# Degree column sums in the setup stage of a fused graph-layer and expert kernel, with the projection schedule around them

A Trainium2 kernel in raw Bass, reviewed for correctness before it was run.

## The reference

~~~python
import numpy as np
import jax
import jax.numpy as jnp
def _softmax(x, axis=-1):
    return jax.nn.softmax(x, axis=axis)
def _gelu(x):
    return jax.nn.gelu(x, approximate=True)
def _silu(x):
    return jax.nn.silu(x)
def _sigmoid(x):
    return jax.nn.sigmoid(x)
def _layernorm(x, axis=-1, eps=1e-05):
    m = jnp.mean(x, axis=axis, keepdims=True)
    v = jnp.var(x, axis=axis, keepdims=True)
    return (x - m) / jnp.sqrt(v + eps)
def _scatter_add(tgt, idx, src, axis=0):
    return tgt.at[idx].add(src)
def _segment_sum(src, seg, n):
    return jax.ops.segment_sum(src, seg, n)
kernel_name = 'mk_adj_ffn_d1_adj_r2_8a59fe'
def setup_inputs(seed: int=0):
    np.random.seed(seed)
    _w = jnp.asarray
    def _rec_inputs():
        import jax
        import jax.numpy as jnp
        _gk = jax.random.key(seed)
        x = 7.22e-05 + 1 * jax.random.normal(jax.random.fold_in(_gk, 1), (8, 2048, 128), jnp.float32)
        _w = (1.0 + jnp.arange(2048, dtype=jnp.float32)) ** (-0.5)
        _w = _w / _w.mean()
        _pij = jnp.clip(0.00390625 * _w[:, None] * _w[None, :], 0.0, 1.0)
        _a = jax.random.uniform(jax.random.fold_in(_gk, 2), (2048, 2048)) < _pij
        _a = jnp.logical_or(_a, jnp.swapaxes(_a, -1, -2))
        _a = jnp.logical_or(_a, jnp.eye(2048, dtype=bool))
        _af = _a.astype(jnp.float32)
        _af = _af * jax.random.uniform(jax.random.fold_in(_gk, 3), (2048, 2048), jnp.float32, 0.05, 0.119748)
        adj = _af
        return (x, adj)
    x, adj = _rec_inputs()
    def _L0_gnn_setup():
        import jax, jax.numpy as jnp
        import numpy as np
        B, N, F_IN, F_OUT = (8, 2048, 128, 128)
        key = jax.random.key(seed)
        k1, k2, k3 = jax.random.split(key, 3)
        H = jax.random.normal(k1, (B, N, F_IN), dtype=jnp.float32)
        W = jax.random.normal(k2, (F_IN, F_OUT), dtype=jnp.float32) * (1.0 / np.sqrt(F_IN))
        A = jax.random.normal(k3, (N, N), dtype=jnp.float32) * (1.414 * np.sqrt(2.0 / (N + N)))
        return {'H': H, 'W': W, 'A': A}
    _L0_gnn_all = _L0_gnn_setup()
    _L0_gnn_in = {k: v for k, v in _L0_gnn_all.items() if k in ('W',)}
    del _L0_gnn_all
    def _L0_ffn_setup():
        import jax, jax.numpy as jnp
        import numpy as np
        NUM_EXPERTS = 8
        TOP_K = 2
        B, S, D = (8, 4096, 128)
        def _moe(tokens, router_w, w1, b1, w2, b2):
            N = tokens.shape[0]
            E = router_w.shape[0]
            logits = tokens.astype(jnp.float32) @ router_w.astype(jnp.float32).T
            probs = jax.nn.softmax(logits, axis=-1)
            rw, re = jax.lax.top_k(probs, TOP_K)
            if TOP_K > 1:
                rw = rw / jnp.maximum(rw.sum(-1, keepdims=True), 1e-12)
            rw = rw.astype(tokens.dtype)
            combine = jnp.zeros((N, E), tokens.dtype).at[jnp.arange(N)[:, None], re].set(rw)
            out = tokens
            for e in range(E):
                h = jax.nn.gelu(tokens @ w1[e] + b1[e], approximate=False)
                y = h @ w2[e] + b2[e]
                out = out + combine[:, e:e + 1] * y
            return out
        key = jax.random.key(seed)
        ks = jax.random.split(key, 4)
        scale = 1.0 / np.sqrt(D).astype(np.float32)
        return {'input_embeddings': jax.random.normal(ks[0], (B, S, D), jnp.float32), 'router_w': jax.random.normal(ks[1], (NUM_EXPERTS, D), jnp.float32) * scale, 'w1': jax.random.normal(ks[2], (NUM_EXPERTS, D, D), jnp.float32) * scale, 'b1': jnp.zeros((NUM_EXPERTS, D), jnp.float32), 'w2': jax.random.normal(ks[3], (NUM_EXPERTS, D, D), jnp.float32) * scale, 'b2': jnp.zeros((NUM_EXPERTS, D), jnp.float32)}
    _L0_ffn_all = _L0_ffn_setup()
    _L0_ffn_in = {k: v for k, v in _L0_ffn_all.items() if k in ('router_w', 'w1', 'b1', 'w2', 'b2')}
    del _L0_ffn_all
    return {'x': x, 'adj': adj, 'L0_gnn_W': _L0_gnn_in['W'], 'L0_ffn_router_w': _L0_ffn_in['router_w'], 'L0_ffn_w1': _L0_ffn_in['w1'], 'L0_ffn_b1': _L0_ffn_in['b1'], 'L0_ffn_w2': _L0_ffn_in['w2'], 'L0_ffn_b2': _L0_ffn_in['b2']}
def reference(x, adj, L0_gnn_W, L0_ffn_router_w, L0_ffn_w1, L0_ffn_b1, L0_ffn_w2, L0_ffn_b2):
    import jax
    import jax.numpy as jnp
    def _L0_gnn_ref(H, W, A):
        import jax, jax.numpy as jnp
        import numpy as np
        B, N, F_IN, F_OUT = (8, 2048, 128, 128)
        HW = jnp.einsum('bnf,fo->bno', H, W)
        A_norm = jax.nn.relu((A + A.T) * 0.5)
        D = jnp.sum(A_norm, axis=1)
        D_safe = jnp.where(D > 0, D, 1.0)
        d_inv_sqrt = jnp.where(D > 0, D_safe ** (-0.5), 0.0)
        DAD = d_inv_sqrt[:, None] * A_norm * d_inv_sqrt[None, :]
        L_norm = jnp.eye(N, dtype=H.dtype) - DAD
        out = jnp.einsum('nm,bmo->bno', L_norm, HW)
        return jax.nn.relu(out)
    def _L0_ffn_ref(input_embeddings, router_w, w1, b1, w2, b2):
        import jax, jax.numpy as jnp
        import numpy as np
        NUM_EXPERTS = 8
        TOP_K = 2
        B, S, D = (8, 4096, 128)
        def _moe(tokens, router_w, w1, b1, w2, b2):
            N = tokens.shape[0]
            E = router_w.shape[0]
            logits = tokens.astype(jnp.float32) @ router_w.astype(jnp.float32).T
            probs = jax.nn.softmax(logits, axis=-1)
            rw, re = jax.lax.top_k(probs, TOP_K)
            if TOP_K > 1:
                rw = rw / jnp.maximum(rw.sum(-1, keepdims=True), 1e-12)
            rw = rw.astype(tokens.dtype)
            combine = jnp.zeros((N, E), tokens.dtype).at[jnp.arange(N)[:, None], re].set(rw)
            out = tokens
            for e in range(E):
                h = jax.nn.gelu(tokens @ w1[e] + b1[e], approximate=False)
                y = h @ w2[e] + b2[e]
                out = out + combine[:, e:e + 1] * y
            return out
        b, s, d = input_embeddings.shape
        tokens = input_embeddings.reshape(b * s, d)
        return _moe(tokens, router_w, w1, b1, w2, b2).reshape(b, s, d)
    x = x + _L0_gnn_ref(_layernorm(x, axis=-1), L0_gnn_W, adj)
    x = x + _L0_ffn_ref(_layernorm(x, axis=-1), L0_ffn_router_w, L0_ffn_w1, L0_ffn_b1, L0_ffn_w2, L0_ffn_b2)
    return x
_drawn_inputs = setup_inputs
def setup_inputs(seed=0):
    import zlib
    import numpy as np
    out = dict(_drawn_inputs(seed))
    spreads = {'L0_ffn_b1': (0.0, 0.354), 'L0_ffn_b2': (0.0, 0.1)}
    factors = {}
    for name, (base, spread) in spreads.items():
        noise = np.random.default_rng([zlib.crc32(name.encode()), seed]).standard_normal(out[name].shape)
        drawn = base * np.exp(spread * noise) if base else spread * noise
        out[name] = jnp.asarray(drawn.astype(out[name].dtype))
    for name, factor in factors.items():
        out[name] = (out[name] * factor).astype(out[name].dtype)
    return out
~~~

## The kernel before

This version deadlocked:

~~~text
DeadlockException: Deadlock detected!
simulate(): machine quiescent with 47 timeline(s) still parked — deadlock:
  core 0 I-1761: parked on DeviceAcquire { device: Engine { engine: PE, component: WAIT_STAGE }, role: OTHER, parts: DeviceParts { mask: 65535, mode: 0 } }
  core 0 I-1761: parked on SemWait { wait: SyncWait { sync_type: semaphore, id: 146, ant_name: Some("hw_kept"), wait_mode: sem_ge_imm, wait_value: Some(10), wait_reg: None }, receive_overhead_ns: 29 }
  core 0 I-1762: parked on DeviceAcquire { device: Engine { engine: PE, component: WAIT_STAGE }, role: OTHER, parts: DeviceParts { mask: 65535, mode: 0 } }
  core 0 I-1763: parked on DeviceAcquire { device: Engine { engine: PE, component: WAIT_STAGE }, role: OTHER, parts: DeviceParts { mask: 65535, mode: 0 } }
  core 0 I-1764: parked on DeviceAcquire { device: Engine { engine: PE, component: WAIT_STAGE }, role: OTHER, parts: DeviceParts { mask: 65535, mode: 0 } }
  core 0 I-1767: parked on DeviceAcquire { device: Engine { engine: PE, component: WAIT_STAGE }, role: OTHER, parts: DeviceParts { mask: 65535, mode: 0 } }
  core 0 I-261: parked on SemWait { wait: SyncWait { sync_type: semaphore, id: 120, ant_name: Some("summed"), wait_mode: sem_ge_imm, wait_value: Some(32), wait_reg: None }, receive_overhead_ns: 0 }
  core 0 I-5440: parked on DeviceAcquire { device: Engine { engine: Activation, component: WAIT_STAGE }, role: OTHER, parts: DeviceParts { mask: 65535, mode: 0 } }
[cut]
~~~

Parts that the change does not touch are left out, as marked.

~~~python
import concourse.bass as bass
from concourse import mybir
from contextlib import ExitStack
FP32 = mybir.dt.float32
FP32R = mybir.dt.float32r
ALU = mybir.AluOpType
ACT = mybir.ActivationFunctionType
AX = mybir.AxisListType
P = 128
class Plan:
    pass
def wait(eng, semaphore, n):
    if not isinstance(n, int) or n > 0:
        eng.wait_ge(semaphore, n)
def block(m, k):
    return 16 * k + m if k < 8 else 16 * m + k - 120
def gnn_moe_kernel(nc, x, adj, gnn_w, router_w, w1, b1, w2, b2, out):
    B, N, D = x.shape
    E = router_w.shape[0]
    MB = N // P
    CW = 512
    Q = CW // P
    U = 2 * MB
# ... lines 24 to 28 left out
    v.s_dram = nc.dram_tensor("s_scratch", (MB, P, 2, MB, P), FP32, kind="Internal").ap()
    v.z_dram = nc.dram_tensor("z_scratch", (U, P, 2, CW), FP32, kind="Internal").ap()
    v.c_dram = nc.dram_tensor("c_scratch", (U, 3 * E, CW), FP32, kind="Internal").ap()
    v.res_dram = nc.dram_tensor("res_scratch", (U, P, CW), FP32, kind="Internal").ap()
# ... lines 33 to 35 left out
    with ctx:
# ... lines 37 to 47 left out
        def sem(name):
            return ctx.enter_context(nc.semaphore(name))
        v.banks = [ctx.enter_context(nc.psum_tensor(f"bank{i}", [P, 512], FP32)) for i in range(8)]
# ... lines 51 to 119 left out
        T = v.T = 4 * Q
# ... lines 121 to 158 left out
        R = v.R = 4
# ... lines 160 to 192 left out
def project_program(nc, sem, v):
    Q, CW, MB = v.Q, v.CW, v.MB
    BANK = [3 if k in (0, 2, 4, 6) else 6 if k in (12, 14) else 5 for k in range(v.U)]
# ... lines 196 to 209 left out
    KEPT_RAW = pr.KEPT_RAW = 4
# ... lines 211 to 215 left out
    SLOT = [k % 4 if k < 12 else (0, 1, 5, 4)[k - 12] if k < MB else k % 2 for k in range(v.U)]
# ... lines 217 to 326 left out
def stage_program(nc, sem, v):
    MB, Q = v.MB, v.Q
# ... lines 329 to 345 left out
    FIRST = [(0, 0), (0, 1), (0, None), (1, None), (1, 0), (1, 1), (0, 2), (1, 2), (0, 3), (1, 3)]
# ... lines 347 to 391 left out
    def high_group(act, u, g):
        G = turn_index(u, g)
# ... lines 394 to 397 left out
    def low_group(dve, u, g):
        G = turn_index(u, g)
# ... lines 400 to 408 left out
def setup_stage(nc, sem, v):
    E, MB, CW, Q, N = v.E, v.MB, v.CW, v.Q, v.N
# ... lines 411 to 427 left out
    ROWS = list(range(MB - 1, -1, -1))
    SET = [r % 3 if r < 8 else 3 + (r - 8) % 6 for r in range(MB)]
    HALVES = [(2, 0), (2, 1), (0, 0), (0, 1), (1, 0), (1, 1)]
    FREED_BY = [None, None, None, 0, 1, 2, 3, 4, 5, 5, 6, 6, 7, 7, 8, 9]
    low = low + [v.low[i][:, h * N // 2:(h + 1) * N // 2] for i, h in HALVES]
    up = up + [v.up[i][:, h * MB // 2:h * MB // 2 + MB // 2 - 1, :] for i, h in HALVES]
    PARTS = [(8, 16), (0, 8)]
    STEPS = 5
    LAST = 9
    ROWS_APART = 12
    JOBS = [2, 2, 2, 2, 0, 0, 0, 1, 1, 1, 1, 0, 0, 0, 0, 0]
    EARLY = sum(JOBS)
    job_first = [sum(JOBS[:r]) for r in range(MB + 1)]
    def ps_a(n):
        return v.banks[(0, 1, 6)[n % 3] if n < 36 else (1, 6)[n % 2]]
    v.acc_free = 34
    ps_d = [v.banks[7], v.banks[7]]
    def n_groups(j):
        return j // Q + 1
    first_group = [sum(n_groups(j) for j in ROWS[:r]) for r in range(MB + 1)]
    v.all_groups = first_group[MB]
    v.until_tenth = first_group[11]
    def until_row(j):
        return first_group[MB - j]
    def part_of(n):
        return [a <= n < b for a, b in PARTS].index(True)
    v.deg_steps_until = lambda n: STEPS * part_of(n) + STEPS
    pr = v.pr = project_program(nc, sem, v)
    st = v.st = stage_program(nc, sem, v)
    def jobs(r):
        return range(job_first[r], job_first[r + 1]) if 0 <= r < MB else range(0)
    def row_part(j, a, b):
        if a < 8:
            return s_tri[:, 16 * a + j:16 * (b - 1) + j + 1:16, :]
        return s_tri[:, 16 * j + a - 120:16 * j + b - 120, :]
    def sync(sp):
        for r, j in enumerate(ROWS):
            s = SET[r]
            for k in jobs(r):
                pr.load(sp, k)
            if r >= 3:
                sp.wait_ge(summed, first_group[FREED_BY[r] + 1])
            sp.dma_start(low[s][:, 0:(j + 1) * P], v.adj[j * P:(j + 1) * P, 0:(j + 1) * P]).then_inc(low_in[s], 16)
            if j:
                sp.dma_start(up[s][:, 0:j, :],
                             v.adj[0:j * P, j * P:(j + 1) * P].rearrange("(i p) n -> p i n", p=P)).then_inc(up_in[s], 16)
        for k in range(EARLY, MB):
            pr.load(sp, k)
    def gpsimd(pool):
        pool.memset(ident[:, :], 0.0).then_inc(consts_made, 1)
        pool.memset(v.one_col[:, :], 1.0).then_inc(consts_made, 1)
        pool.memset(v.mean_of[:, :], 1.0 / P).then_inc(consts_made, 1)
        pool.memset(v.neg_half[:, :], -0.5).then_inc(consts_made, 1)
        pool.memset(v.col_sum[:, MB - 1, :], 0.0).then_inc(consts_made, 1)
        for e in range(E):
            pool.memset(v.rev_iota[:, :, e:e + 1], float(E - e)).then_inc(consts_made, 1)
        pool.wait_ge(consts_made, 5 + E)
        pool.affine_select(out=ident[:, :], in_=ident[:, :], compare_op=ALU.not_equal, fill=1.0,
                           base=0, pattern=[[-1, P]], channel_multiplier=1).then_inc(consts_made, 1)
        def add_columns(j):
            pool.wait_ge(relued, until_row(j))
            wait(pool, col_added, 14 - j)
            for a, b in ((0, min(j, 8)), (8, j)):
                if b > a:
                    into = v.col_sum[:, a:b, :]
                    held = row_part(MB - 1, a, b) if j == MB - 2 else into
                    last = pool.tensor_tensor(out=into, in0=held, in1=row_part(j, a, b), op=ALU.add)
            last.then_inc(col_added, 1)
        def root(p):
            a, b = PARTS[p]
            pool.wait_ge(deg_step, STEPS * p + 4)
            pool.tensor_tensor(out=v.d_inv[:, a:b], in0=v.deg_safe[:, a:b], in1=v.neg_half[:, a:b],
                               op=ALU.pow).then_inc(d_ready, 1)
        for r, j in enumerate(ROWS):
            if r < 4:
                pr.invert(pool, jobs(r))
            for k in jobs(r - 1):
                if k < pr.KEPT_RAW:
                    pr.scale_kept(pool, k)
            if r >= 4 and jobs(r):
                pr.invert(pool, jobs(r))
            if LAST <= j <= MB - 2:
                add_columns(j)
            if r == 9:
                root(0)
        pr.invert(pool, [EARLY])
        root(1)
        for k in range(EARLY + 1, MB):
            pr.invert(pool, [k])
    def scalar(act):
        act.dma_start(v.gnn_w_sb[:, :], v.gnn_w).then_inc(small_in, 16)
        with nc.allow_non_contiguous_dma(reason="small transposed constants"):
            act.dma_start(v.rwt_sb[:, :], v.router_w.rearrange("e d -> d e")).then_inc(small_in, 16)
            act.dma_start(v.b1_sb[:, :], v.b1.rearrange("e h -> h e")).then_inc(small_in, 16)
        def relu(r, j, g):
            n = first_group[r] + g
            act.wait_ge(summed, n + 1)
            row = row_part(j, Q * g, min(Q * g + Q, j + 1))
            act.activation(row, row, ACT.Relu, accum_out=v.deg_low[:, j, g:g + 1]).then_inc(relued, 1)
        def y_high(m):
            act.wait_ge(d_ready, part_of(m) + 1)
            pr.wait_scaled(act, MB - 1 - m)
            if m < 8:
                act.wait_ge(summed, first_group[12])
            act.activation(v.y0_hi[:, m, :], v.hw0[:, m, :], ACT.Identity,
                           scale=v.d_inv[:, m:m + 1]).then_inc(y_hi_done, 1)
        act.wait_ge(zeroed, 1)
        for r, j in enumerate(ROWS[:ROWS_APART]):
            for k in jobs(r):
                pr.copy_x(act, k)
            for g in range(n_groups(j)):
                relu(r, j, g)
            for k in jobs(r) if r < 4 else range(r - 1, r) if r in (8, 9, 10, 11) else range(7, 8) if r == 4 else ():
                if k and r < 4:
                    pr.keep(act, k - 1)
                elif r >= 4:
                    pr.keep(act, k)
            if r in (5, 6):
                st.high_group(act, 0, r - 5)
            if r == 10:
                st.high_direct(act, 0)
                y_high(15)
                y_high(14)
        y_high(13)
        y_high(12)
        relu(12, 3, 0)
        y_high(11)
        relu(13, 2, 0)
        y_high(10)
        relu(14, 1, 0)
        y_high(9)
        relu(15, 0, 0)
        st.high_direct(act, 1)
        st.high_group(act, 1, 0)
        y_high(8)
        st.high_group(act, 1, 1)
        pr.copy_x(act, 12)
        act.wait_ge(pr.xt_turned, EARLY)
        act.wait_ge(pr.x_mv_done, EARLY)
        st.high_group(act, 0, 2)
        y_high(7)
        pr.keep(act, 12)
        pr.copy_x(act, 13)
        y_high(6)
        st.high_group(act, 1, 2)
        pr.keep(act, 13)
        pr.copy_x(act, 14)
        y_high(5)
        y_high(4)
        st.high_group(act, 0, 3)
        pr.keep(act, 14)
        pr.copy_x(act, 15)
        y_high(3)
        st.high_group(act, 1, 3)
        pr.keep(act, 15)
        y_high(2)
        y_high(1)
        y_high(0)
    def tensor(pe):
        pe.wait_ge(consts_made, 6 + E)
        def turn(r, j, g):
            n = first_group[r] + g
            s = SET[r]
            if g == 0:
                same = [i for i in range(r + 1) if SET[i] == s]
                pe.wait_ge(low_in[s], 16 * len(same))
                if j:
                    pe.wait_ge(up_in[s], 16 * len([i for i in same if ROWS[i]]))
            if n >= 36:
                pe.wait_ge(summed, n - 1)
            elif n >= 3:
                pe.wait_ge(summed, n - 2)
            for k in range(Q * g, min(Q * g + Q, j + 1)):
                src = up[s][:, k, :] if k < j else low[s][:, j * P:(j + 1) * P]
                i = k - Q * g
                last = pe.transpose(ps_a(n)[:, i * P:(i + 1) * P], src, ident[:, :])
            last.then_inc(turned, 1)
        def column_sum(k):
            if k == MB - 2:
                column = s_tri[:, block(MB - 1, k), :]
                pe.wait_ge(relued, until_row(MB - 1))
            else:
                column = v.col_sum[:, k, :]
                wait(pe, col_added, min(14 - k, 14))
            pe.matmul(ps_d[part_of(k)][:, k:k + 1], column, v.one_col[:, :], start=True, stop=True).then_inc(col_done, 1)
        pe.wait_ge(small_in, 16 * v.small_loads)
        pr.average_w(pe)
        for r, j in enumerate(ROWS[:ROWS_APART]):
            for k in jobs(r):
                pr.turn_x(pe, k)
                if k and k != 8:
                    pr.project(pe, k - 1)
            if r in (4, 11):
                pr.project(pe, 7 if r == 4 else 11)
            for g in range(n_groups(j)):
                turn(r, j, g)
            if r == 5:
                pe.wait_ge(relued, until_row(MB - 1))
                st.turn_group(pe, 0, 0)
            if r == 6:
                pe.wait_ge(pr.hw_kept, 7)
                st.turn_group(pe, 0, 1)
                for k in (14, 13, 12):
                    column_sum(k)
            if r == 8:
                for k in (11, 10, 9, 8):
                    column_sum(k)
        v.column_sum, v.turn_last = column_sum, turn
    def vector(dve):
        dve.memset(v.deg_low[:, :, :], 0.0).then_inc(zeroed, 1)
        dve.memset(v.x_mv[:, :, 2:3], v.EPS).then_inc(zeroed, 1)
        dve.wait_ge(zeroed, 2)
        def add(r, j, g):
            n = first_group[r] + g
            s = SET[r]
            dve.wait_ge(turned, n + 1)
            a, b = Q * g, min(Q * g + Q, j + 1)
            dve.tensor_tensor(out=row_part(j, a, b),
                              in0=ps_a(n)[:, 0:(b - a) * P].rearrange("p (a f) -> p a f", f=P),
                              in1=low[s][:, a * P:b * P].rearrange("p (a f) -> p a f", f=P),
                              op=ALU.add).then_inc(summed, 1)
        def add_columns(j):
            dve.wait_ge(relued, until_row(j))
            dve.wait_ge(col_added, 14 - j)
            into = v.col_sum[:, 0:j, :]
            dve.tensor_tensor(out=into, in0=into, in1=row_part(j, 0, j), op=ALU.add).then_inc(col_added, 1)
        def degrees(p):
            a, b = PARTS[p]
            first = STEPS * p
            dve.wait_ge(relued, until_row(a))
            dve.tensor_reduce(out=v.deg_row[:, a:b], in_=v.deg_low[:, a:b, :], axis=AX.X, op=ALU.add).then_inc(deg_step, 1)
            dve.wait_ge(deg_step, first + 1)
            dve.wait_ge(col_done, MB - a)
            dve.tensor_tensor(out=v.deg_raw[:, a:b], in0=ps_d[p][:, a:b], in1=v.deg_row[:, a:b], op=ALU.add).then_inc(deg_step, 1)
            dve.wait_ge(deg_step, first + 2)
            dve.tensor_scalar(v.deg_none[:, a:b], v.deg_raw[:, a:b], 0.0, None, ALU.is_le).then_inc(deg_step, 1)
            dve.wait_ge(deg_step, first + 3)
            dve.scalar_tensor_tensor(out=v.deg_safe[:, a:b], in0=v.deg_raw[:, a:b], scalar=0.5, in1=v.deg_none[:, a:b],
                                     op0=ALU.mult, op1=ALU.add).then_inc(deg_step, 1)
            dve.wait_ge(deg_step, first + 4)
            dve.tensor_scalar(v.deg_neg[:, a:b], v.deg_safe[:, a:b], -2.0, None, ALU.mult).then_inc(deg_step, 1)
        def outward():
            dve.wait_ge(d_ready, len(PARTS))
            dve.tensor_scalar(v.d_out[:, :], v.d_inv[:, :], -0.5, None, ALU.mult).then_inc(d_out_made, 1)
        def y_low(m):
            dve.wait_ge(y_hi_done, MB - m)
            dve.scalar_tensor_tensor(out=v.y0_lo[:, m, :], in0=v.hw0[:, m, :], scalar=v.d_inv[:, m:m + 1],
                                     in1=v.y0_hi[:, m, :].bitcast(FP32), op0=ALU.mult,
                                     op1=ALU.subtract).then_inc(y_lo_done, 1)
        pr.centre_w(dve)
        for r, j in enumerate(ROWS[:ROWS_APART]):
            for k in jobs(r):
                pr.statistics(dve, k)
            for g in range(n_groups(j)):
                add(r, j, g)
            if r in (5, 6):
                st.low_group(dve, 0, r - 5)
            if r == 8:
                degrees(0)
                for u in range(2):
                    st.diagonal(dve, u)
            if r == 9:
                add_columns(8)
            if r == 10:
                st.low_direct(dve, 0)
                y_low(15)
                y_low(14)
        y_low(13)
        y_low(12)
        add_columns(7)
        add(12, 3, 0)
        y_low(11)
        add_columns(6)
        add(13, 2, 0)
        y_low(10)
        add_columns(5)
        add(14, 1, 0)
        y_low(9)
        add_columns(4)
        add(15, 0, 0)
        st.low_direct(dve, 1)
        st.low_group(dve, 1, 0)
        y_low(8)
        add_columns(3)
        add_columns(2)
        add_columns(1)
        st.low_group(dve, 1, 1)
        pr.statistics(dve, 12)
        degrees(1)
        st.low_group(dve, 0, 2)
        y_low(7)
        pr.statistics(dve, 13)
        y_low(6)
        st.low_group(dve, 1, 2)
        pr.statistics(dve, 14)
        y_low(5)
        y_low(4)
        st.low_group(dve, 0, 3)
        pr.statistics(dve, 15)
        y_low(3)
        st.low_group(dve, 1, 3)
        y_low(2)
        y_low(1)
        outward()
        y_low(0)
    stage = Plan()
    stage.sync, stage.gpsimd, stage.tensor, stage.scalar, stage.vector = sync, gpsimd, tensor, scalar, vector
    return stage
def graph_stage(nc, sem, v):
    B, E, MB, CW, Q, U, T = v.B, v.E, v.MB, v.CW, v.Q, v.U, v.T
    ident, pr, st = v.ident, v.pr, v.st
    acc = [v.banks[0], v.banks[1]]
    ps_z, ps_r = v.banks[6], v.banks[7]
    acc_done = st.acc_done
    stage_in = [sem(f"stage_in{i}") for i in range(2)]
    evicted = sem("evicted")
    x_res_in = sem("x_res_in")
    x1_done = sem("x1_done")
    mv_done = sem("mv_done")
    var_done = sem("var_done")
    rstd_done = sem("rstd_done")
    z_done = sem("z_done")
    res_done = sem("res_done")
    zt_done = sem("zt_done")
    z_hi_done = sem("z_hi_done")
    z_lo_done = sem("z_lo_done")
    router_zeroed = sem("router_zeroed")
    euler_made = sem("euler_made")
    router_hi = sem("router_hi")
    router_lo = sem("router_lo")
    logits_done = sem("logits_done")
    logits_turned = sem("logits_turned")
    logits_added = sem("logits_added")
    route_step = sem("route_step")
    shift_done = sem("shift_done")
    exp_done = sem("exp_done")
    gate_done = sem("gate_done")
    gate_turned = sem("gate_turned")
    res_out = [sem(f"res_out{h}") for h in range(2)]
    z_out = [sem(f"z_out{h}") for h in range(2)]
    gate_out = [sem(f"gate_out{h}") for h in range(2)]
    gate_last = sem("gate_last")
    v.acc_done = acc_done
    v.half_stores = [[(res_out[h], 16 * MB), (z_out[h], 16 * MB), (gate_out[h], 16 * MB - 64 * h)]
                     for h in range(2)]
    v.half_stores[1].append((gate_last, 64))
    STEPS_A, STEPS_B = 11, 6
    STEPS = STEPS_A + STEPS_B
    def half(u):
        return u // MB
    def node_block(u):
        return MB - 1 - u if u < MB else u - MB
    def unit(u):
        return MB * half(u) + node_block(u)
    def jobs(u):
        return [MB + 2 * (u - 8), MB + 2 * (u - 8) + 1] if 8 <= u < MB else []
    def store_gates(eng, batch):
        eng.wait_ge(gate_turned, batch + 1)
        for i in range(4):
            eng.dma_start(v.c_dram[unit(4 * batch + i)],
                          v.gate_x[32 * i:32 * i + 3 * E, :, :].rearrange("e t c -> e (t c)")).then_inc(
                              gate_last if batch == U // 4 - 1 else gate_out[half(4 * batch)], 16)
    diagonal = v.router[:, :, :].rearrange("p i c -> p (i c)").rearrange("p (i c) -> p i c", c=P + 32)
    each_router, each_rest = diagonal[:, :, 0:E], diagonal[:, :, E:2 * E]
    LATE = [[], [], [0], [1, 2]] + [[u - 1] for u in range(4, U)]
    def landed(eng, sems, u):
        if u > MB:
            eng.wait_ge(sems[1], 16 * (u - MB))
        elif u > 0:
            eng.wait_ge(sems[0], 16 * u)
    def sync(sp):
        def store_stage(u):
            sp.wait_ge(st.lo_made, st.ops_until[u])
            sp.dma_start(v.s_dram[node_block(u)], v.stage[u % 2][:, :, :, :].bitcast(FP32)).then_inc(st.stage_out[u % 2], 16)
        def load_stage(n):
            s = (n + 1) % 2
            sp.wait_ge(acc_done, MB + n - 1)
            if n == 2:
                for i in range(2):
                    sp.wait_ge(st.stage_out[i], 16 * 7)
            sp.dma_start(v.stage[s][:, :, :, :].bitcast(FP32), v.s_dram[n]).then_inc(stage_in[s], 16)
        def load_x(u):
            wait(sp, x1_done, u)
            sp.dma_start(v.x_res[:, :, :], v.x_units[half(u), node_block(u)]).then_inc(x_res_in, 16)
        def store_unit(u):
            sp.wait_ge(res_done, u + 1)
            sp.dma_start(v.res_dram[unit(u)], v.res[:, :, :].rearrange("p q f -> p (q f)")).then_inc(res_out[half(u)], 16)
            sp.wait_ge(z_hi_done, u + 1)
            sp.wait_ge(z_lo_done, u + 1)
            sp.dma_start(v.z_dram[unit(u)], v.z_hl[:, :, :].bitcast(FP32)).then_inc(z_out[half(u)], 16)
        v.store_unit, v.store_gates = store_unit, store_gates
        sp.wait_ge(v.summed, v.all_groups)
        for u in range(U):
            if MB < u + 1 < U and node_block(u + 1) >= 2:
                load_stage(node_block(u + 1))
            if u < MB - 2:
                store_stage(u)
            load_x(u)
            for k in jobs(u + 1):
                pr.load(sp, k)
            if u == MB + 4:
                sp.wait_ge(acc_done, MB)
                v.load_weights(sp)
# ... lines 831 to 840 left out
    def tensor(pe):
# ... lines 842 to 858 left out
        ROUTE_AT = 4
# ... lines 860 to 1211 left out
def expert_stage(nc, sem, v):
    E, MB, CW, Q, U, R = v.E, v.MB, v.CW, v.Q, v.U, v.R
# ... lines 1214 to 1216 left out
    LAG = 3
    KNOWN = 8
# ... lines 1219 to 1243 left out
    HW = CW // 2
# ... lines 1245 to 1474 left out
_INS = ["x", "adj", "L0_gnn_W", "L0_ffn_router_w", "L0_ffn_w1", "L0_ffn_b1", "L0_ffn_w2", "L0_ffn_b2"]
def kernel(**inputs):
# ... lines 1477 to 1481 left out
    for name in _INS:
        a = np.ascontiguousarray(inputs[name])
        arrays[f"in_{name}"] = a
        args.append(nc.dram_tensor(f"in_{name}", a.shape, mybir.dt.from_np(a.dtype), kind="ExternalInput").ap())
    args.append(nc.dram_tensor("out", inputs["x"].shape, FP32, kind="ExternalOutput").ap())
# ... lines 1487 to 1490 left out
~~~

## The change

The setup stage builds the symmetrised, relued adjacency by rows, sums its columns on TensorE, and turns the row and column sums into inverse square-root degrees. Meanwhile the first sixteen projection units go through PSUM into `hw0`, to be scaled into the high and low parts of `y0`. The change makes the first batch of column sums cover all eight columns 15 to 8, so that `degrees(0)` receives the eight increments of `col_done` it waits for and a full set of columns to read.

~~~diff
--- before.py
+++ after.py
@@ -626,9 +626,9 @@
                 st.turn_group(pe, 0, 0)
             if r == 6:
                 pe.wait_ge(pr.hw_kept, 7)
                 st.turn_group(pe, 0, 1)
-                for k in (14, 13, 12):
+                for k in (15, 14, 13, 12):
                     column_sum(k)
             if r == 8:
                 for k in (11, 10, 9, 8):
                     column_sum(k)
~~~

## The check

The check is the build for the chip, then a run in the instruction-level simulator with its race detector on. The run must end, and the outputs must be finite and agree with the reference within bounds. The ways it can end:

A. it passes
B. a data race: two accesses to the same memory (SBUF, PSUM or DRAM) that nothing orders, a PSUM bank conflict among them
C. a semaphore race: a wait that different increments can meet, or an increment or clear that is not ordered with a wait and can change what the wait sees
D. deadlock or hang: instructions wait on each other for ever, whether the build finds the cycle, the simulator stops, or the run times out
E. NaN or inf turns up in an output or on the way
F. wrong values: finite, but they differ from the reference by more than the check allows
G. a read of memory that was never written or still holds another tile's data, or an access out of bounds
H. the build refuses the kernel: no space, an operand or instruction that the hardware rules do not allow, or a check of the builder such as low-precision accumulation
I. the chip stops the program with an error

## The review, before the run

**The changed line.** `degrees(0)` waits `col_done, MB - a` = 16 - 8 = 8. The old lists, (14, 13, 12) and (11, 10, 9, 8), gave 7, so VectorE stopped after row step 8 with `summed` at 30. That fits SP parked on 32 and PE on `hw_kept` 10. With 15 added the count is 8.

- `column_sum(15)` takes the else branch. Its wait count is min(-1, 14), so `wait` emits nothing.
- Its operand `col_sum[:, 15, :]` is zeroed by Pool, and PE has waited `consts_made, 6 + E` (5 + E memsets plus the affine select). Safe.
- It writes column 15 of bank 7, which is inside the 8:16 that `degrees(0)` reads. By the PSUM page, a new group's start clears bits and leaves data, and each column is a single matmul. Safe.
- Column k (13 down to 0) waits `col_added` 14 - k. Pool adds rows 14 to 9 (6 increments), VectorE adds 8 to 1 (8 more). Safe.
- Column 7 needs the increment from `add_columns(8)`, which follows `degrees(0)` on VectorE. The bank 7 read and later writes are therefore ordered. Safe.

**Behind the old stop.**
- `root(0)` waits `deg_step` 4, and `degrees(0)` supplies it.
- `y_high(15)` and `y_high(14)` follow on ScalarE at row step 10, and `y_low` pairs with them. No cycle found in the visible code.
- `first_group` ends at 40, and the `FREED_BY` waits agree with the buffer sets.

**Projection units: the least trusted place.** `JOBS` gives units 0–7 at row steps 0–3 and units 8, 9, 10, 11 at steps 7, 8, 9, 10. PE projects 7 at step 4, then 8, 9, 10, 11 at steps 8, 9, 10, 11. ScalarE keeps 0–6 in steps 0–3 and 7 at step 4.

For steps 8–11 ScalarE uses `range(r - 1, r) if r in (8, 9, 10, 11)`, which is units 7, 8, 9, 10. After the loop come `keep` 12, 13, 14 and 15. Unit 7 is therefore kept twice and unit 11 never. No other visible engine program calls `keep`.

The total is still 16, and 12 by the end of step 11, so counting waits on `hw_kept` pass. Nothing hangs to expose the error.

**Is it a race?** Units 7–11 all use bank 5.
- The second `keep(7)` comes after `relu(8, ...)`, which waits for `summed` 30. That needs `turned` 30, from PE transposes issued after `project(8)`.
- PE completes in order (TensorE page), so the read follows `project(8)`.
- `project(9)` presumably waits `hw_kept` 9, which this second keep supplies. The logged PE wait on 10 fits `project(10)` in the same pattern.
- The same chain holds at steps 9, 10 and 11, so the accesses look ordered.

The data are still wrong: unit 7's place receives projection 8, and units 8, 9 and 10 receive projections 9, 10 and 11.

**The missing unit.** `y_high(m)` calls `pr.wait_scaled(act, MB - 1 - m)`, so unit 11 belongs to `hw0[:, 4, :]`. Nothing shown writes that block. `y_high(4)` reads it with `ACT.Identity`, and `y_low(4)` reads it again.

If `hw0` has its own memory, the simulator's fill for unwritten bytes is NaN. It passes through the scale into `y0_hi`, then through the graph matmul into every output row of that half. If the bytes alias an older buffer, on a chip the result is likely finite but wrong.

The earlier run stopped long before `y_high(4)`, so its log could not show this. The bodies of `keep`, `project` and `wait_scaled` are left out. No plausible body makes the list 0–7, 7, 8, 9, 10, 12–15 cover unit 11.

**Numerics otherwise.** The zero-degree guard and the -0.5 power look right.

Chances: A 5%, B 8%, C 2%, D 9%, E 42%, F 14%, G 18%, H 1%, I 1%.

Forecast: E

## The result

The version read memory that it had not written, or went out of bounds.

~~~text
RuntimeError: Attempt to read data for sbuf tensor hw0_95 (id: 52) accessed memory that's uninitialized
~~~

## The repair

A later version passed the same check. Against the failing version:

~~~diff
--- before.py
+++ after.py
@@ -531,23 +531,20 @@
                 act.wait_ge(summed, first_group[12])
             act.activation(v.y0_hi[:, m, :], v.hw0[:, m, :], ACT.Identity,
                            scale=v.d_inv[:, m:m + 1]).then_inc(y_hi_done, 1)
         act.wait_ge(zeroed, 1)
         for r, j in enumerate(ROWS[:ROWS_APART]):
             for k in jobs(r):
                 pr.copy_x(act, k)
             for g in range(n_groups(j)):
                 relu(r, j, g)
-            for k in jobs(r) if r < 4 else range(r - 1, r) if r in (8, 9, 10, 11) else range(7, 8) if r == 4 else ():
-                if k and r < 4:
-                    pr.keep(act, k - 1)
-                elif r >= 4:
-                    pr.keep(act, k)
+            for k in [k - 1 for k in jobs(r) if k] if r < 4 else [7] if r == 4 else [r] if r >= 8 else []:
+                pr.keep(act, k)
             if r in (5, 6):
                 st.high_group(act, 0, r - 5)
             if r == 10:
                 st.high_direct(act, 0)
                 y_high(15)
                 y_high(14)
         y_high(13)
         y_high(12)
         relu(12, 3, 0)
~~~

## Why

**The cause.** The fault lies in a line the change did not touch, ScalarE's list of kept units:

`for k in jobs(r) if r < 4 else range(r - 1, r) if r in (8, 9, 10, 11) else range(7, 8) if r == 4 else ():`

For `r < 4` the loop calls `pr.keep(act, k - 1)`. `JOBS` places units 0–7 in steps 0–3, so units 0–6 are kept there, and step 4 keeps unit 7. At steps 8, 9, 10 and 11, `range(r - 1, r)` gives 7, 8, 9 and 10. After the loop come `pr.keep(act, 12)` through `pr.keep(act, 15)`. Unit 7 is kept twice and unit 11 never.

From step 8 on, PE runs one unit ahead of that list. Units 8, 9, 10 and 11 are the jobs of steps 7, 8, 9 and 10. The call `pr.project(pe, k - 1)` gives `project(8)`, `project(9)` and `project(10)` at steps 8, 9 and 10. The branch `if r in (4, 11)` gives `project(11)` at step 11. So `keep(r)` belongs to step r, and the list is one unit late.

**How the message comes about.** `y_high(m)` calls `pr.wait_scaled(act, MB - 1 - m)` and reads `v.hw0[:, m, :]`, which ties unit 11 to block 4. Before `y_high(4)`, ScalarE's code has 14 keeps: seven, then one, then four, then units 12 and 13. A wait on the keep count for unit 11 is therefore met although its block was never filled. In code order every other unit's keep comes before its `y_high`, and `y_low(4)` waits for `y_high(4)`. The first unfilled read in the code shown is thus `y_high(4)` on `hw0`, the tensor named in the message.

**Why the earlier run did not show it.** `degrees(0)` waits for `col_done` 8 after the adds of step 8, and the old lists gave 3 + 4 = 7. `summed` stopped at `first_group[9]` = 30. SP's last row waits for `first_group[10]` = 32, as logged. ScalarE then had nine keeps, and PE is logged parked on `hw_kept` 10. Adding column 15 was right: the version after it got as far as the `hw0` read, and the passing version keeps that line.

**The repair.** `[r] if r >= 8` gives units 8, 9, 10 and 11, since the loop ends at step 11. That fills block 4, so it is a cure. The other branches of the new expression yield the same units as before: 0–6 from steps 0–3, 7 at step 4, none at 5–7. They are rewriting only. The total stays at 16 keeps.

The same change also lines up units 8–10. `BANK` puts units 7–11 all in bank 5, so the old late list probably copied projection 8 into unit 7's block, and so on through unit 10. Finite wrong values would then have remained even if block 4 alone had been filled (not run).

**Not settled.** The message names the tensor but not the instruction or block. The bodies of `keep`, `project` and `wait_scaled` are left out, so the block and the wait count rest on the index arithmetic above.

## On a chip

It would most likely do harm: nothing in the code shown fills block 4 of `hw0` before it is read, so `y_high(4)` would scale whatever those bytes hold, and units 7 to 10 would probably carry their neighbours' projections, giving wrong output with no error. This rests on the code, namely the keep list, `BANK` and `y_high`; nothing was run on a chip.

## The review in hindsight

The review found the cause and the place: "Unit 7 is therefore kept twice and unit 11 never", and then block 4 read by `y_high(4)`. It nevertheless chose E and left G at 18%.

The step that went wrong is "If `hw0` has its own memory, the simulator's fill for unwritten bytes is NaN. It passes through the scale into `y0_hi`". This assumed the read is allowed to return its bytes. The tool objected at the read itself. No code line shows that behaviour, but code order does show that the unwritten read comes before any NaN it could produce, so the read was the first event to name.

The deciding step was listing every `keep` argument by step and comparing it with the units projected, instead of relying on the total of 16.

## What to carry to other kernels

When one engine's loop drains what another engine's loop produces, list the actual indices on both sides: a duplicate and an omission cancel in the total, and counting waits can still pass. After a change that removes a deadlock, review the code beyond the old stop as unrun, because the earlier run proved nothing about it. If a block is never written, weigh its first read as a failure of its own, ahead of what the bytes would later do.
